# A change to a kernel

A Trainium2 kernel in Tile for eight cores. Each change is traced through the code before it is run; then its result is given, and at the end why.

## The reference

~~~python
import numpy as np
import jax
import jax.numpy as jnp
def _softmax(x, axis=-1):
    return jax.nn.softmax(x, axis=axis)
def _gelu(x):
    return jax.nn.gelu(x, approximate=True)
def _silu(x):
    return jax.nn.silu(x)
def _sigmoid(x):
    return jax.nn.sigmoid(x)
def _layernorm(x, axis=-1, eps=1e-5):
    m = jnp.mean(x, axis=axis, keepdims=True)
    v = jnp.var(x, axis=axis, keepdims=True)
    return (x - m) / jnp.sqrt(v + eps)
def _scatter_add(tgt, idx, src, axis=0):
    return tgt.at[idx].add(src)
def _segment_sum(src, seg, n):
    return jax.ops.segment_sum(src, seg, n)
kernel_name = 'mk_adj_resnorm_d1_adj_1024_4cbaf3'
def setup_float32(seed: int = 0):
    np.random.seed(seed)
    _w = jnp.asarray
    def _rec_inputs():
        import jax
        import jax.numpy as jnp
        _gk = jax.random.key(0)
        x = -0.0002928 + 1 * jax.random.normal(jax.random.fold_in(_gk, 1), (4096, 1024), jnp.float32)
        _w = (1.0 + jnp.arange(4096, dtype=jnp.float32)) ** -0.5
        _w = _w / _w.mean()
        _pij = jnp.clip(0.0078125 * _w[:, None] * _w[None, :], 0.0, 1.0)
        _a = jax.random.uniform(jax.random.fold_in(_gk, 2), (4096, 4096)) < _pij
        _af = _a.astype(jnp.float32)
        adj = _af
        return x, adj
    x, adj = _rec_inputs()
    def _L0_gnn_setup():
        import jax, jax.numpy as jnp
        import numpy as np
        N = 4096
        D_IN = 1024
        H = 16
        DH = D_IN // H
        ALPHA = 0.2
        MASK_VAL = -65500.0
        key = jax.random.key(0)
        ks = jax.random.split(key, 7)
        x = jax.random.normal(ks[0], (N, D_IN), dtype=jnp.float32)
        adj = jax.random.randint(ks[1], (N, N), 0, 2).astype(jnp.float32)
        s = 1.0 / np.sqrt(D_IN)
        W_seq = jax.random.normal(ks[2], (D_IN, D_IN), dtype=jnp.float32) * s
        a1 = jax.random.normal(ks[3], (DH,), dtype=jnp.float32) / np.sqrt(DH)
        a2 = jax.random.normal(ks[4], (DH,), dtype=jnp.float32) / np.sqrt(DH)
        W_out = jax.random.normal(ks[5], (D_IN, D_IN), dtype=jnp.float32) * s
        b_out = jax.random.normal(ks[6], (D_IN,), dtype=jnp.float32) * 0.01
        return {'x': x, 'adj': adj, 'W_seq': W_seq, 'a1': a1, 'a2': a2, 'W_out': W_out, 'b_out': b_out}
    _L0_gnn_all = _L0_gnn_setup()
    _L0_gnn_in = {k: v for k, v in _L0_gnn_all.items() if k in ('W_seq', 'a1', 'a2', 'W_out', 'b_out', )}
    del _L0_gnn_all
    return {
        "x": x,
        "adj": adj,
        "L0_gnn_W_seq": _L0_gnn_in["W_seq"],
        "L0_gnn_a1": _L0_gnn_in["a1"],
        "L0_gnn_a2": _L0_gnn_in["a2"],
        "L0_gnn_W_out": _L0_gnn_in["W_out"],
        "L0_gnn_b_out": _L0_gnn_in["b_out"],
    }
def reference_float32(x, adj, L0_gnn_W_seq, L0_gnn_a1, L0_gnn_a2, L0_gnn_W_out, L0_gnn_b_out):
    import jax
    import jax.numpy as jnp
    def _L0_gnn_ref(x, adj, W_seq, a1, a2, W_out, b_out):
        import jax, jax.numpy as jnp
        import numpy as np
        N = 4096
        D_IN = 1024
        H = 16
        DH = D_IN // H
        ALPHA = 0.2
        MASK_VAL = -65500.0
        seq = (x @ W_seq).reshape(N, H, DH)
        score1 = jnp.einsum('nhd,d->hn', seq, a1)
        score2 = jnp.einsum('nhd,d->hn', seq, a2)
        scores = score1[:, :, None] + score2[:, None, :]
        scores = jax.nn.leaky_relu(scores, negative_slope=ALPHA)
        scores = scores + (1.0 - adj)[None, :, :] * MASK_VAL
        attn = jax.nn.softmax(scores, axis=-1)
        hidden = jnp.einsum('hij,jhd->ihd', attn, seq).reshape(N, D_IN)
        hidden = hidden @ W_out + b_out
        return jax.nn.elu(hidden)
    x = _layernorm(x + _L0_gnn_ref(x, adj, L0_gnn_W_seq, L0_gnn_a1, L0_gnn_a2, L0_gnn_W_out, L0_gnn_b_out), axis=-1)
    return x
_drawn_inputs = setup_float32
def setup_float32(seed=0):
    import zlib
    import numpy as np
    out = dict(_drawn_inputs(seed))
    spreads = {}
    factors = {'L0_gnn_b_out': 6.155}
    for name, (base, spread) in spreads.items():
        noise = np.random.default_rng([zlib.crc32(name.encode()), seed]).standard_normal(out[name].shape)
        drawn = base * np.exp(spread * noise) if base else spread * noise
        out[name] = jnp.asarray(drawn.astype(out[name].dtype))
    for name, factor in factors.items():
        out[name] = (out[name] * factor).astype(out[name].dtype)
    return out
def setup_inputs():
    return {k: jnp.asarray(v).astype(jnp.bfloat16) for k, v in setup_float32(0).items()}
def reference(**inputs):
    out = reference_float32(**{k: v.astype(jnp.float32) for k, v in inputs.items()})
    return jax.tree.map(lambda v: v.astype(jnp.bfloat16), out)
~~~

## The kernel

This version passes the check below.

~~~python
from contextlib import ExitStack
from concourse import bass, mybir
from concourse import replica_groups as RG
from concourse.libnrt import PhysicalAddress, get_dma_mask_from_physical
from concourse.masks import make_identity
A = mybir.ActivationFunctionType
O = mybir.AluOpType
AX = mybir.AxisListType
BF = mybir.dt.bfloat16
F32 = mybir.dt.float32
P = 128
H = 16
DH = 64
E1 = 65
NG = 4
HG = H // NG
VW = HG * E1
GW = 4 * (VW + HG) + 2 * (VW + HG)
def input_shard_spec():
    return {"adj": (("core_a", "core_b", "hbm"), None)}
def kernel(tc, ins, outs):
    nc = tc.nc
    x, adj = ins["x"], ins["adj"]
    wseq, wout = ins["L0_gnn_W_seq"], ins["L0_gnn_W_out"]
    a1, a2, bout = ins["L0_gnn_a1"], ins["L0_gnn_a2"], ins["L0_gnn_b_out"]
    out = outs[0]
    groups = [list(range(8))]
    es = ExitStack()
    with es:
        keep = es.enter_context(tc.sbuf_pool(name="keep", bufs=1))
        ident = keep.tile([P, P], BF, name="ident")
        make_identity(nc, ident[:])
        xs = keep.tile([P, 4, 1024], BF, name="xs")
        ones = keep.tile([1, P], BF, name="ones")
        R16 = keep.tile([P, 4, H], BF, name="R16")
        s1k = keep.tile([P, 4, H], F32, name="s1k")
        Wa = keep.tile([P, NG, 8, 8], BF, name="Wa")
        hidT = keep.tile([P, 8, 512], BF, name="hidT")
        adjD = keep.tile([P, 4, 5, 512], BF, name="adjD")
        adjX = keep.tile([P, 4, 3, 512], BF, name="adjX")
        An = keep.tile([P, 4, 4, 3, P], BF, name="An")
        Vs = [keep.tile([P, 8, GW], BF, name=f"V{g}") for g in range(NG)]
        rpool = es.enter_context(tc.sbuf_pool(name="rpool", bufs=3))
        psR = es.enter_context(tc.psum_pool(name="psR", bufs=1))
        nc.vector.memset(ones[:], 1.0)
        def vviews(g):
            full = Vs[g][:]
            V = full[:, :, 0:4 * VW].rearrange("p r (t h e) -> p r t h e", t=4, e=E1)
            o = 4 * VW
            C = full[:, :, o:o + 4 * HG].rearrange("p r (t h) -> p r t h", t=4)
            o += 4 * HG
            nC = full[:, :, o:o + 2 * HG].rearrange("p r (t h) -> p r t h", t=2)
            o += 2 * HG
            Vp = full[:, :, o:o + 2 * VW].rearrange("p r (t h e) -> p r t h e", t=2, e=E1)
            return V, C, nC, Vp
        def make_R(h):
            pr = psR.tile([P, 512], F32, name="pr")
            for t in range(4):
                nc.tensor.matmul(pr[:, t * P:(t + 1) * P], R16[:, t, h:h + 1].broadcast_to([P, P]), ident[:], start=True, stop=True)
            rb = rpool.tile([P, 512], BF, name="rb")
            nc.scalar.copy(rb[:], pr[:])
            return rb
        with (
            tc.sbuf_pool(name="pre", bufs=1) as pre,
            tc.sbuf_pool(name="prem", bufs=1) as prem,
            tc.psum_pool(name="psT", bufs=3) as psT,
            tc.psum_pool(name="psS", bufs=3) as psS,
            tc.psum_pool(name="psW", bufs=1) as psW,
        ):
            stg = [pre.tile([P, 4, 5, P], BF, name=f"stg{q}") for q in range(4)]
            W = pre.tile([P, NG, 8, 256], BF, name="W")
            abd = pre.tile([P, 2, 2], BF, name="abd")
            Bf = pre.tile([P, 4, H], F32, name="Bf")
            xT = hidT
            WT = adjD[:].rearrange("p q j i -> p (q j i)")[:, 0:8192].rearrange("p (c k) -> p c k", c=8)
            wv = wseq.rearrange("(k p) c -> p k c", p=P)
            pid = nc.sync.partition_id()
            for g in (0, 1, 2):
                nc.scalar.dma_start(out=W[:, g], in_=wv[:, :, g * 256:(g + 1) * 256])
            nc.vector.memset(abd[:], 0.0)
            for w, aw in ((0, a1), (1, a2)):
                for hh in range(2):
                    nc.gpsimd.dma_start(out=abd[hh * DH:(hh + 1) * DH, hh, w:w + 1], in_=aw[:, None])
            for t in range(0, 4, 2):
                nc.sync.dma_start(out=xs[:, t:t + 2, :], in_=x[bass.ds(pid * 512 + t * P, 2 * P), :].rearrange("(t p) c -> p t c", p=P))
            nc.sync.dma_start(out=W[:, 3], in_=wv[:, :, 768:1024])
            adv = adj.rearrange("(t p) (q c) -> p t q c", p=P, q=4)
            def load_adj(q):
                st = stg[q]
                nc.sync.dma_start(out=An[:, :, q, 0:2, :].rearrange("p t j c -> p t (j c)"), in_=adv[:, :, q, 0:256])
                nc.sync.dma_start(out=st[:, :, 0:2, :].rearrange("p t j c -> p t (j c)"), in_=adv[:, :, q, 256:512])
                nc.sync.dma_start(out=An[:, :, q, 2, :], in_=adv[:, :, q, 512:640])
                nc.sync.dma_start(out=st[:, :, 2:5, :].rearrange("p t j c -> p t (j c)"), in_=adv[:, :, q, 640:1024])
            for q in range(4):
                load_adj(q)
            flip = [0]
            def pcopy(dst, src):
                flip[0] ^= 1
                if flip[0]:
                    nc.scalar.copy(dst, src)
                else:
                    nc.vector.tensor_copy(dst, src)
            psw = psW.tile([P, 8, 8, 4], F32, name="psw")
            def make_Wa(g):
                for c2 in range(2):
                    pt = psT.tile([P, 8, P], BF, name="pt")
                    for k in range(8):
                        nc.tensor.transpose(pt[:, k, :], W[:, g, k, c2 * P:(c2 + 1) * P], ident[:])
                    c = g * 2 + c2
                    pcopy(WT[:, c, :].rearrange("p (k j) -> p k j", k=8), pt[:])
                    for k in range(8):
                        nc.tensor.matmul(psw[:, k, c, :], WT[:, c, k * P:(k + 1) * P], abd[:].rearrange("p a b -> p (a b)"), start=True, stop=True)
                nc.vector.tensor_copy(Wa[:, g], psw[:, :, 2 * g:2 * g + 2, :].rearrange("p k c j -> p k (c j)"))
            Bp = pre.tile([P, 2, H], F32, name="Bp")
            mines = []
            def scores(g):
                pssc = psS.tile([P, 4, HG, 2], F32, name="ps")
                for t in range(4):
                    for k in range(8):
                        nc.tensor.matmul(pssc[:, t].rearrange("p h w -> p (h w)"), xT[:, k, t * P:(t + 1) * P], Wa[:, g, k, :], start=(k == 0), stop=(k == 7))
                s1v = pssc[:, :, :, 0]
                s2v = pssc[:, :, :, 1]
                hs = slice(g * HG, (g + 1) * HG)
                mine = prem.tile([P, GW], BF, name=f"mine{g % 2}")
                Vm = mine[:, 0:4 * VW].rearrange("p (t h e) -> p t h e", t=4, e=E1)
                o = 4 * VW
                Cm = mine[:, o:o + 4 * HG].rearrange("p (t h) -> p t h", t=4)
                o += 4 * HG
                nCm = mine[:, o:o + 2 * HG].rearrange("p (t h) -> p t h", t=2)
                o += 2 * HG
                Vp = mine[:, o:o + 2 * VW].rearrange("p (t h e) -> p t h e", t=2, e=E1)
                nc.scalar.activation(Bf[:, :, hs], s2v, A.Exp)
                nc.scalar.activation(Bp[:, :, hs], s2v[:, 0:2], A.Exp, scale=0.2)
                nc.scalar.activation(Cm, s2v, A.Exp, scale=-0.8)
                nc.scalar.copy(Vm[:, :, :, DH], Bf[:, :, hs])
                nc.scalar.copy(Vp[:, :, :, DH], Bp[:, :, hs])
                nc.gpsimd.tensor_scalar(nCm, Cm[:, 0:2, :], -1.0, None, op0=O.mult)
                nc.scalar.activation(R16[:, :, hs], s1v, A.Exp, scale=0.8)
                nc.scalar.copy(s1k[:, :, hs], s1v)
                return mine, Vm, Vp, hs
            make_Wa(0)
            for t in range(4):
                pt = psT.tile([P, 8, P], BF, name="pt")
                for k in range(8):
                    nc.tensor.transpose(pt[:, k, :], xs[:, t, k * P:(k + 1) * P], ident[:])
                pcopy(xT[:, :, t * P:(t + 1) * P], pt[:])
            def adjT(q):
                st = stg[q]
                for dst, src, n in ((adjD[:, q, 0:2], st[:, :, 0:2, :], 2), (adjD[:, q, 2:4], st[:, :, 2:4, :], 2),
                                    (adjD[:, q, 4:5], st[:, :, 4:5, :], 1), (adjX[:, q, 0:2], An[:, :, q, 0:2, :], 2),
                                    (adjX[:, q, 2:3], An[:, :, q, 2:3, :], 1)):
                    pt = psT.tile([P, 2, 4, P], BF, name="pt")
                    for jj in range(n):
                        for t in range(4):
                            nc.tensor.transpose(pt[:, jj, t, :], src[:, t, jj, :], ident[:])
                    pcopy(dst.rearrange("p a (t i) -> p a t i", t=4), pt[:, 0:n])
            rbs = {}
            incs = []
            with tc.collective(replica_groups=groups, shared_outs=[v[:] for v in Vs], sems=NG) as cc:
                for g in range(NG):
                    if g == 1:
                        for g1 in range(1, NG):
                            make_Wa(g1)
                        for q in range(2):
                            adjT(q)
                        rbs[0] = make_R(0)
                        rbs[1] = make_R(1)
                    mine, Vm, Vp, hs = scores(g)
                    for th in range(2):
                        ps = psS.tile([P, 2, HG, DH], F32, name="ps")
                        for t2 in range(2):
                            t = th * 2 + t2
                            for k in range(8):
                                nc.tensor.matmul(
                                    ps[:, t2].rearrange("p h e -> p (h e)"), xT[:, k, t * P:(t + 1) * P],
                                    W[:, g, k, :], start=(k == 0), stop=(k == 7))
                        tsl = slice(th * 2, th * 2 + 2)
                        nc.vector.tensor_tensor(
                            Vm[:, tsl, :, 0:DH], ps[:], Bf[:, tsl, hs, None].broadcast_to([P, 2, HG, DH]), op=O.mult)
                        if th == 0:
                            nc.vector.tensor_tensor(
                                Vp[:, :, :, 0:DH], ps[:], Bp[:, :, hs, None].broadcast_to([P, 2, HG, DH]), op=O.mult)
                    incs.append(cc.remote_dma_broadcast_einops(Vs[g][:], mine[:], remote_sem=cc.sems[g], repeat="R p f -> S p R f"))
                    if g == 1:
                        for q in range(2, 4):
                            adjT(q)
                for g in range(NG):
                    cc.wait_inc(cc.sems[g], incs[g], acquire=[Vs[g][:]])
        with (
            tc.sbuf_pool(name="work", bufs=4, reuse_waits="tile") as work,
            tc.sbuf_pool(name="xw", bufs=6, reuse_waits="tile") as xw,
            tc.psum_pool(name="psA", bufs=2, reuse_waits="tile") as psA,
            tc.psum_pool(name="psX", bufs=3, reuse_waits="tile") as psX,
            tc.psum_pool(name="psH", bufs=2, reuse_waits="tile") as psH,
        ):
            for h in range(H):
                g, hh = divmod(h, HG)
                V, C, nC, Vp = vviews(g)
                rb = rbs[h] if h in rbs else make_R(h)
                dg = work.tile([P, 4, P], BF, name="dg")
                nc.vector.tensor_tensor(dg[:], rb[:].rearrange("p (t i) -> p t i", t=4), ident[:, None, :].broadcast_to([P, 4, P]), op=O.mult)
                acc = psA.tile([P, 4, E1], F32, name="acc")
                state = {"n": 0}
                total = 44 * 4
                def mm(stat, mov):
                    for ib in range(4):
                        n = state["n"]
                        state["n"] += 1
                        nc.tensor.matmul(acc[:, ib, :], stat[:, ib * P:(ib + 1) * P], mov, start=(n == 0), stop=(n == total - 1))
                late = []
                for q in range(4):
                    xt = []
                    for xi, (r, t) in enumerate(((2 * q, 0), (2 * q, 1), (2 * q + 1, 0))):
                        rm = psX.tile([P, 512], F32, name="rm")
                        for ib in range(4):
                            nc.tensor.matmul(rm[:, ib * P:(ib + 1) * P], An[:, ib, q, xi, :], dg[:, ib, :], start=True, stop=True)
                        Tx = xw.tile([P, 512], BF, name="Tx")
                        nc.scalar.activation(Tx[:], rm[:], A.Relu, bias=nC[:, r, t, hh:hh + 1])
                        xt.append((Tx, r, t, xi))
                    T = work.tile([P, 5, 512], BF, name="T")
                    dj = ((2 * q + 1, 2), (2 * q + 1, 3), (2 * q, 2), (2 * q, 3), (2 * q + 1, 1))
                    slots = (3, 4, 0, 1, 2)
                    for (r, t), s in zip(dj, slots):
                        nc.vector.tensor_scalar(T[:, s, :], rb[:], C[:, r, t, hh:hh + 1], None, op0=O.max)
                        if s == 4:
                            nc.gpsimd.tensor_tensor(T[:, 3:5], T[:, 3:5], adjD[:, q, 3:5], op=O.mult)
                    nc.vector.tensor_tensor(T[:, 0:3], T[:, 0:3], adjD[:, q, 0:3], op=O.mult)
                    for Tx, r, t, xi in xt:
                        mm(adjX[:, q, xi, :], Vp[:, r, t, hh, :])
                    for r, t, s in ((2 * q, 2, 0), (2 * q, 3, 1), (2 * q + 1, 1, 2)):
                        mm(T[:, s, :], V[:, r, t, hh, :])
                    for Tx, r, t, xi in xt:
                        mm(Tx[:], V[:, r, t, hh, :])
                    for a in late:
                        mm(*a)
                    late = [(T[:, s, :], V[:, 2 * q + 1, t, hh, :]) for t, s in ((2, 3), (3, 4))]
                for a in late:
                    mm(*a)
                rec = work.tile([P, 4], F32, name="rec")
                nc.vector.reciprocal(rec[:], acc[:, :, DH])
                if h % 2 == 0:
                    hid = work.tile([P, 4, 2, DH], BF, name="hid")
                for ib in range(4):
                    nc.scalar.activation(hid[:, ib, h % 2, :], acc[:, ib, 0:DH], A.Copy, scale=rec[:, ib:ib + 1])
                if h % 2 == 1:
                    ph = psH.tile([P, 4, P], BF, name="ph")
                    for ib in range(4):
                        nc.tensor.transpose(ph[:, ib, :], hid[:, ib].rearrange("p a e -> p (a e)"), ident[:])
                    nc.scalar.copy(hidT[:, h // 2, :], ph[:].rearrange("p t i -> p (t i)"))
        with (
            tc.sbuf_pool(name="tail", bufs=2) as tail,
            tc.psum_pool(name="psO", bufs=2) as psO,
        ):
            bo = tail.tile([1, 1024], BF, name="bo")
            nc.sync.dma_start(out=bo[:], in_=bout[None, :])
            wo = Vs[0][:].rearrange("p r f -> p (r f)")[:, 0:8192].rearrange("p (k c) -> p k c", k=8)
            nc.sync.dma_start(out=wo, in_=wout.rearrange("(k p) c -> p k c", p=P))
            ob = adjX[:].rearrange("p q j i -> p (q j i)")[:, 0:4096].rearrange("p (t c) -> p t c", t=4)
            Gs = [Vs[g][:].rearrange("p r f -> p (r f)")[:, 0:8192].rearrange("p (r c) -> p r c", r=8) for g in (1, 2, 3)]
            Gs.append(adjD[:].rearrange("p q j i -> p (q j i)")[:, 0:8192].rearrange("p (r c) -> p r c", r=8))
            mh = tail.tile([P, 1], F32, name="mh")
            nc.gpsimd.memset(mh[:], -0.5)
            for ib in range(4):
                po = psO.tile([P, 2, 512], F32, name="po")
                for c in range(2):
                    nc.tensor.matmul(po[:, c, :], ones[:], bo[:, c * 512:(c + 1) * 512], start=True, stop=False)
                    for k in range(8):
                        nc.tensor.matmul(po[:, c, :], hidT[:, k, ib * P:(ib + 1) * P], wo[:, k, c * 512:(c + 1) * 512], start=False, stop=(k == 7))
                pof = po[:].rearrange("p a b -> p (a b)")
                ex = tail.tile([P, 1024], BF, name="ex")
                z = tail.tile([P, 1024], F32, name="z")
                st = tail.tile([P, 2, 6], F32, name="st")
                mv_ = tail.tile([P, 2], F32, name="mv_")
                sd = tail.tile([P, 1], F32, name="sd")
                rs = tail.tile([P, 1], F32, name="rs")
                nm = tail.tile([P, 1], F32, name="nm")
                nc.scalar.activation(ex[:], pof, A.Exp)
                nc.vector.scalar_tensor_tensor(z[:], pof, 0.0, xs[:, ib, :], op0=O.max, op1=O.add)
                nc.vector.scalar_tensor_tensor(z[:], ex[:], 1.0, z[:], op0=O.min, op1=O.add)
                for c in range(2):
                    nc.vector.bn_stats(out=st[:, c, :], in_=z[:, c * 512:(c + 1) * 512])
                nc.vector.bn_aggr(out=mv_[:], in_=st[:])
                nc.vector.tensor_scalar(sd[:], mv_[:, 1:2], 1e-5, None, op0=O.add)
                nc.gpsimd.tensor_tensor(rs[:], sd[:], mh[:], op=O.pow)
                nc.vector.scalar_tensor_tensor(nm[:], mv_[:, 0:1], -1.0, rs[:], op0=O.mult, op1=O.mult)
                nc.scalar.activation(ob[:, ib, :], z[:], A.Identity, scale=rs[:], bias=nm[:])
            ov = out.rearrange("(r t p) c -> p r t c", p=P, t=4)
            with tc.collective(replica_groups=groups, shared_outs=Gs, sems=4) as cc:
                for arm in tc.SwitchCoreId([mybir.EngineType.Pool], n=128):
                    rank = arm.logical % 8
                    base = arm.logical - rank
                    tgt = RG.logical_to_physical_core_id(base, arm.node_id_4)
                    pa = PhysicalAddress.from_phys(tgt, node_id=arm.node_id_4)
                    if rank == 0:
                        cc.wait_entry_barrier(synchronizes=Gs)
                        tot = 0
                        for r in range(1, 8):
                            src = RG.logical_to_physical_core_id(base + r, arm.node_id_4)
                            tot += get_dma_mask_from_physical(src, tgt).bit_count()
                        for ib in range(4):
                            cc.wait_inc(cc.sems[ib], tot, acquire=[Gs[ib]])
                    else:
                        mask = get_dma_mask_from_physical(arm.pa.phys, tgt)
                        for ib in range(4):
                            cc.remote_dma(Gs[ib][:, rank, :], ob[:, ib, :], remote_sem=cc.sems[ib], pid=pa.pnc, routing_id=pa.rid, dma_engine_mask=mask)
            n = 0
            for ib in range(4):
                for r in range(8):
                    src = ob[:, ib, :] if r == 0 else Gs[ib][:, r, :]
                    (nc.sync if n % 2 == 0 else nc.scalar).dma_start(out=ov[:, r, ib, :], in_=src)
                    n += 1
~~~

## The check

Each version is built for the chip and then run in the instruction-level simulator with its race detector on. The run must end, and the outputs must be finite and agree with the reference within bounds. A version can fail by a data race, a semaphore race, a deadlock, NaN or inf, wrong values, a read of memory that it has not written, or a refusal by the build. The simulator fills memory that was never written with NaN and refuses most reads of bytes that still belong to an earlier tile. Tile gives a tile its slot at its first write; tiles of one tag take their slots in the order in which the code first writes them, while other ready work may be reordered; a deadlock over slots is found when the kernel is built. The race detector takes semaphore waits and drains, with what follows from them, as order. Queue order serves between TensorE's matmuls and transposes, except in the row-tile case below; on another engine it does not order a compute instruction's write after an earlier compute instruction's read, whatever the distance. It also counts as data races, when nothing orders them, two engines on one PSUM bank and 32-partition quadrant, reads included; two matmuls from different row tiles of one tiling mode into one bank and quadrant; and two Pool instructions in which different Q7 cores both read or both write the same 16 partitions, the cores being counted from each operand's start partition. A wait on an engine's compute instruction covers its earlier compute instructions. Most reads of SBUF or PSUM bytes last written under another tensor's name are refused, padding included.

## Change 1, to the kernel above

~~~diff
--- before.py
+++ after.py
@@ -30,18 +30,35 @@
         keep = es.enter_context(tc.sbuf_pool(name="keep", bufs=1))
         ident = keep.tile([P, P], BF, name="ident")
         make_identity(nc, ident[:])
-        xs = keep.tile([P, 4, 1024], BF, name="xs")
         ones = keep.tile([1, P], BF, name="ones")
         R16 = keep.tile([P, 4, H], BF, name="R16")
         s1k = keep.tile([P, 4, H], F32, name="s1k")
+        Bf = keep.tile([P, 4, H], F32, name="Bf")
+        Bp = keep.tile([P, 2, H], F32, name="Bp")
+        abd = keep.tile([P, 2, 2], BF, name="abd")
         Wa = keep.tile([P, NG, 8, 8], BF, name="Wa")
         hidT = keep.tile([P, 8, 512], BF, name="hidT")
         adjD = keep.tile([P, 4, 5, 512], BF, name="adjD")
         adjX = keep.tile([P, 4, 3, 512], BF, name="adjX")
         An = keep.tile([P, 4, 4, 3, P], BF, name="An")
         Vs = [keep.tile([P, 8, GW], BF, name=f"V{g}") for g in range(NG)]
+        Vf = [v[:].rearrange("p r f -> p (r f)") for v in Vs]
+        W = Vf[3][:, 0:8192].rearrange("p (g k c) -> p g k c", g=NG, k=8)
+        stg = [Vf[3][:, 8192:10752]] + [Vf[2][:, i * 2560:(i + 1) * 2560] for i in range(3)]
+        stg = [v.rearrange("p (t j c) -> p t j c", t=4, j=5) for v in stg]
+        xs = Vf[2][:, 7680:11776].rearrange("p (t c) -> p t c", t=4)
         rpool = es.enter_context(tc.sbuf_pool(name="rpool", bufs=3))
-        psR = es.enter_context(tc.psum_pool(name="psR", bufs=1))
+        body = ExitStack()
+        prem = body.enter_context(tc.sbuf_pool(name="prem", bufs=1))
+        work = body.enter_context(tc.sbuf_pool(name="work", bufs=4, reuse_waits="tile"))
+        xw = body.enter_context(tc.sbuf_pool(name="xw", bufs=6, reuse_waits="tile"))
+        psA = body.enter_context(tc.psum_pool(name="psA", bufs=2, reuse_waits="tile"))
+        psX = body.enter_context(tc.psum_pool(name="psX", bufs=6, reuse_waits="tile"))
+        def bank():
+            px = psX.tile([P, 512], F32, name="px")
+            return px[:]
+        def bbank():
+            return bank().bitcast(BF).rearrange("p (k c) -> p k c", k=8)
         nc.vector.memset(ones[:], 1.0)
         def vviews(g):
             full = Vs[g][:]
@@ -54,33 +71,23 @@
             Vp = full[:, :, o:o + 2 * VW].rearrange("p r (t h e) -> p r t h e", t=2, e=E1)
             return V, C, nC, Vp
         def make_R(h):
-            pr = psR.tile([P, 512], F32, name="pr")
+            pr = bank()
             for t in range(4):
                 nc.tensor.matmul(pr[:, t * P:(t + 1) * P], R16[:, t, h:h + 1].broadcast_to([P, P]), ident[:], start=True, stop=True)
             rb = rpool.tile([P, 512], BF, name="rb")
             nc.scalar.copy(rb[:], pr[:])
             return rb
-        with (
-            tc.sbuf_pool(name="pre", bufs=1) as pre,
-            tc.sbuf_pool(name="prem", bufs=1) as prem,
-            tc.psum_pool(name="psT", bufs=3) as psT,
-            tc.psum_pool(name="psS", bufs=3) as psS,
-            tc.psum_pool(name="psW", bufs=1) as psW,
-        ):
-            stg = [pre.tile([P, 4, 5, P], BF, name=f"stg{q}") for q in range(4)]
-            W = pre.tile([P, NG, 8, 256], BF, name="W")
-            abd = pre.tile([P, 2, 2], BF, name="abd")
-            Bf = pre.tile([P, 4, H], F32, name="Bf")
+        with body:
             xT = hidT
             WT = adjD[:].rearrange("p q j i -> p (q j i)")[:, 0:8192].rearrange("p (c k) -> p c k", c=8)
             wv = wseq.rearrange("(k p) c -> p k c", p=P)
             pid = nc.sync.partition_id()
-            for g in (0, 1, 2):
-                nc.scalar.dma_start(out=W[:, g], in_=wv[:, :, g * 256:(g + 1) * 256])
             nc.vector.memset(abd[:], 0.0)
             for w, aw in ((0, a1), (1, a2)):
                 for hh in range(2):
-                    nc.gpsimd.dma_start(out=abd[hh * DH:(hh + 1) * DH, hh, w:w + 1], in_=aw[:, None])
+                    nc.scalar.dma_start(out=abd[hh * DH:(hh + 1) * DH, hh, w:w + 1], in_=aw[:, None])
+            for g in (0, 1, 2):
+                nc.scalar.dma_start(out=W[:, g], in_=wv[:, :, g * 256:(g + 1) * 256])
             for t in range(0, 4, 2):
                 nc.sync.dma_start(out=xs[:, t:t + 2, :], in_=x[bass.ds(pid * 512 + t * P, 2 * P), :].rearrange("(t p) c -> p t c", p=P))
             nc.sync.dma_start(out=W[:, 3], in_=wv[:, :, 768:1024])
@@ -100,28 +107,26 @@
                     nc.scalar.copy(dst, src)
                 else:
                     nc.vector.tensor_copy(dst, src)
-            psw = psW.tile([P, 8, 8, 4], F32, name="psw")
             def make_Wa(g):
+                psw = bank()[:, 0:64].rearrange("p (k c j) -> p k c j", k=8, c=2)
                 for c2 in range(2):
-                    pt = psT.tile([P, 8, P], BF, name="pt")
+                    pt = bbank()
                     for k in range(8):
                         nc.tensor.transpose(pt[:, k, :], W[:, g, k, c2 * P:(c2 + 1) * P], ident[:])
                     c = g * 2 + c2
-                    pcopy(WT[:, c, :].rearrange("p (k j) -> p k j", k=8), pt[:])
+                    pcopy(WT[:, c, :].rearrange("p (k j) -> p k j", k=8), pt)
                     for k in range(8):
-                        nc.tensor.matmul(psw[:, k, c, :], WT[:, c, k * P:(k + 1) * P], abd[:].rearrange("p a b -> p (a b)"), start=True, stop=True)
-                nc.vector.tensor_copy(Wa[:, g], psw[:, :, 2 * g:2 * g + 2, :].rearrange("p k c j -> p k (c j)"))
-            Bp = pre.tile([P, 2, H], F32, name="Bp")
-            mines = []
+                        nc.tensor.matmul(psw[:, k, c2, :], WT[:, c, k * P:(k + 1) * P], abd[:].rearrange("p a b -> p (a b)"), start=True, stop=True)
+                nc.vector.tensor_copy(Wa[:, g], psw.rearrange("p k c j -> p k (c j)"))
             def scores(g):
-                pssc = psS.tile([P, 4, HG, 2], F32, name="ps")
+                pssc = bank()[:, 0:32].rearrange("p (t h w) -> p t h w", t=4, w=2)
                 for t in range(4):
                     for k in range(8):
                         nc.tensor.matmul(pssc[:, t].rearrange("p h w -> p (h w)"), xT[:, k, t * P:(t + 1) * P], Wa[:, g, k, :], start=(k == 0), stop=(k == 7))
                 s1v = pssc[:, :, :, 0]
                 s2v = pssc[:, :, :, 1]
                 hs = slice(g * HG, (g + 1) * HG)
-                mine = prem.tile([P, GW], BF, name=f"mine{g % 2}")
+                mine = prem.tile([P, GW], BF, name=f"mine{g}")
                 Vm = mine[:, 0:4 * VW].rearrange("p (t h e) -> p t h e", t=4, e=E1)
                 o = 4 * VW
                 Cm = mine[:, o:o + 4 * HG].rearrange("p (t h) -> p t h", t=4)
@@ -140,60 +145,42 @@
                 return mine, Vm, Vp, hs
             make_Wa(0)
             for t in range(4):
-                pt = psT.tile([P, 8, P], BF, name="pt")
+                pt = bbank()
                 for k in range(8):
                     nc.tensor.transpose(pt[:, k, :], xs[:, t, k * P:(k + 1) * P], ident[:])
-                pcopy(xT[:, :, t * P:(t + 1) * P], pt[:])
+                pcopy(xT[:, :, t * P:(t + 1) * P], pt)
             def adjT(q):
                 st = stg[q]
                 for dst, src, n in ((adjD[:, q, 0:2], st[:, :, 0:2, :], 2), (adjD[:, q, 2:4], st[:, :, 2:4, :], 2),
                                     (adjD[:, q, 4:5], st[:, :, 4:5, :], 1), (adjX[:, q, 0:2], An[:, :, q, 0:2, :], 2),
                                     (adjX[:, q, 2:3], An[:, :, q, 2:3, :], 1)):
-                    pt = psT.tile([P, 2, 4, P], BF, name="pt")
+                    pt = bbank().rearrange("p (a t) c -> p a t c", a=2)
                     for jj in range(n):
                         for t in range(4):
                             nc.tensor.transpose(pt[:, jj, t, :], src[:, t, jj, :], ident[:])
                     pcopy(dst.rearrange("p a (t i) -> p a t i", t=4), pt[:, 0:n])
             rbs = {}
-            incs = []
-            with tc.collective(replica_groups=groups, shared_outs=[v[:] for v in Vs], sems=NG) as cc:
-                for g in range(NG):
-                    if g == 1:
-                        for g1 in range(1, NG):
-                            make_Wa(g1)
-                        for q in range(2):
-                            adjT(q)
-                        rbs[0] = make_R(0)
-                        rbs[1] = make_R(1)
-                    mine, Vm, Vp, hs = scores(g)
-                    for th in range(2):
-                        ps = psS.tile([P, 2, HG, DH], F32, name="ps")
-                        for t2 in range(2):
-                            t = th * 2 + t2
-                            for k in range(8):
-                                nc.tensor.matmul(
-                                    ps[:, t2].rearrange("p h e -> p (h e)"), xT[:, k, t * P:(t + 1) * P],
-                                    W[:, g, k, :], start=(k == 0), stop=(k == 7))
-                        tsl = slice(th * 2, th * 2 + 2)
+            def seqV(g, cc, i):
+                mine, Vm, Vp, hs = scores(g)
+                for th in range(2):
+                    ps = bank().rearrange("p (t h e) -> p t h e", t=2, e=DH)
+                    for t2 in range(2):
+                        t = th * 2 + t2
+                        for k in range(8):
+                            nc.tensor.matmul(
+                                ps[:, t2].rearrange("p h e -> p (h e)"), xT[:, k, t * P:(t + 1) * P],
+                                W[:, g, k, :], start=(k == 0), stop=(k == 7))
+                    tsl = slice(th * 2, th * 2 + 2)
+                    nc.vector.tensor_tensor(
+                        Vm[:, tsl, :, 0:DH], ps, Bf[:, tsl, hs, None].broadcast_to([P, 2, HG, DH]), op=O.mult)
+                    if th == 0:
                         nc.vector.tensor_tensor(
-                            Vm[:, tsl, :, 0:DH], ps[:], Bf[:, tsl, hs, None].broadcast_to([P, 2, HG, DH]), op=O.mult)
-                        if th == 0:
-                            nc.vector.tensor_tensor(
-                                Vp[:, :, :, 0:DH], ps[:], Bp[:, :, hs, None].broadcast_to([P, 2, HG, DH]), op=O.mult)
-                    incs.append(cc.remote_dma_broadcast_einops(Vs[g][:], mine[:], remote_sem=cc.sems[g], repeat="R p f -> S p R f"))
-                    if g == 1:
-                        for q in range(2, 4):
-                            adjT(q)
-                for g in range(NG):
-                    cc.wait_inc(cc.sems[g], incs[g], acquire=[Vs[g][:]])
-        with (
-            tc.sbuf_pool(name="work", bufs=4, reuse_waits="tile") as work,
-            tc.sbuf_pool(name="xw", bufs=6, reuse_waits="tile") as xw,
-            tc.psum_pool(name="psA", bufs=2, reuse_waits="tile") as psA,
-            tc.psum_pool(name="psX", bufs=3, reuse_waits="tile") as psX,
-            tc.psum_pool(name="psH", bufs=2, reuse_waits="tile") as psH,
-        ):
-            for h in range(H):
+                            Vp[:, :, :, 0:DH], ps, Bp[:, :, hs, None].broadcast_to([P, 2, HG, DH]), op=O.mult)
+                return mine
+            def send(cc, i, g, mine):
+                return cc.remote_dma_broadcast_einops(Vs[g][:], mine[:], remote_sem=cc.sems[i], repeat="R p f -> S p R f")
+            hids = [None]
+            def head(h):
                 g, hh = divmod(h, HG)
                 V, C, nC, Vp = vviews(g)
                 rb = rbs[h] if h in rbs else make_R(h)
@@ -211,11 +198,11 @@
                 for q in range(4):
                     xt = []
                     for xi, (r, t) in enumerate(((2 * q, 0), (2 * q, 1), (2 * q + 1, 0))):
-                        rm = psX.tile([P, 512], F32, name="rm")
+                        rm = bank()
                         for ib in range(4):
                             nc.tensor.matmul(rm[:, ib * P:(ib + 1) * P], An[:, ib, q, xi, :], dg[:, ib, :], start=True, stop=True)
                         Tx = xw.tile([P, 512], BF, name="Tx")
-                        nc.scalar.activation(Tx[:], rm[:], A.Relu, bias=nC[:, r, t, hh:hh + 1])
+                        nc.scalar.activation(Tx[:], rm, A.Relu, bias=nC[:, r, t, hh:hh + 1])
                         xt.append((Tx, r, t, xi))
                     T = work.tile([P, 5, 512], BF, name="T")
                     dj = ((2 * q + 1, 2), (2 * q + 1, 3), (2 * q, 2), (2 * q, 3), (2 * q + 1, 1))
@@ -239,14 +226,38 @@
                 rec = work.tile([P, 4], F32, name="rec")
                 nc.vector.reciprocal(rec[:], acc[:, :, DH])
                 if h % 2 == 0:
-                    hid = work.tile([P, 4, 2, DH], BF, name="hid")
+                    hids[0] = work.tile([P, 4, 2, DH], BF, name="hid")
+                hid = hids[0]
                 for ib in range(4):
                     nc.scalar.activation(hid[:, ib, h % 2, :], acc[:, ib, 0:DH], A.Copy, scale=rec[:, ib:ib + 1])
                 if h % 2 == 1:
-                    ph = psH.tile([P, 4, P], BF, name="ph")
+                    ph = bbank()
                     for ib in range(4):
                         nc.tensor.transpose(ph[:, ib, :], hid[:, ib].rearrange("p a e -> p (a e)"), ident[:])
-                    nc.scalar.copy(hidT[:, h // 2, :], ph[:].rearrange("p t i -> p (t i)"))
+                    nc.scalar.copy(hidT[:, h // 2, :], ph[:, 0:4].rearrange("p t i -> p (t i)"))
+            with tc.collective(replica_groups=groups, shared_outs=[v[:] for v in Vs[0:2]], sems=2) as cc:
+                i0 = send(cc, 0, 0, seqV(0, cc, 0))
+                for g in range(1, NG):
+                    make_Wa(g)
+                adjT(0)
+                adjT(1)
+                rbs[0] = make_R(0)
+                i1 = send(cc, 1, 1, seqV(1, cc, 1))
+                cc.wait_inc(cc.sems[0], i0, acquire=[Vs[0][:]])
+                cc.wait_inc(cc.sems[1], i1, acquire=[Vs[1][:]])
+            adjT(2)
+            adjT(3)
+            head(0)
+            m2 = seqV(2, None, 0)
+            m3 = seqV(3, None, 0)
+            head(1)
+            with tc.collective(replica_groups=groups, shared_outs=[v[:] for v in Vs[2:4]], sems=2) as cc:
+                i0 = send(cc, 0, 2, m2)
+                i1 = send(cc, 1, 3, m3)
+                cc.wait_inc(cc.sems[0], i0, acquire=[Vs[2][:]])
+                cc.wait_inc(cc.sems[1], i1, acquire=[Vs[3][:]])
+            for h in range(2, H):
+                head(h)
         with (
             tc.sbuf_pool(name="tail", bufs=2) as tail,
             tc.psum_pool(name="psO", bufs=2) as psO,
@@ -258,6 +269,8 @@
             ob = adjX[:].rearrange("p q j i -> p (q j i)")[:, 0:4096].rearrange("p (t c) -> p t c", t=4)
             Gs = [Vs[g][:].rearrange("p r f -> p (r f)")[:, 0:8192].rearrange("p (r c) -> p r c", r=8) for g in (1, 2, 3)]
             Gs.append(adjD[:].rearrange("p q j i -> p (q j i)")[:, 0:8192].rearrange("p (r c) -> p r c", r=8))
+            xs = tail.tile([P, 4, 1024], BF, name="xs")
+            nc.sync.dma_start(out=xs[:], in_=x[bass.ds(pid * 512, 512), :].rearrange("(t p) c -> p t c", p=P))
             mh = tail.tile([P, 1], F32, name="mh")
             nc.gpsimd.memset(mh[:], -0.5)
             for ib in range(4):
~~~

### Trace

**Step 1, the diff in order.**
- `keep`: the tile `xs` goes. `Bf`, `Bp`, `abd` enter. `W` and `stg[0]` become views of V3; `stg[1..3]` and `xs` become views of V2.
- Pools: psR, psT, psS, psW, psH go. psA has 2 slots and psX 6, tag `px`. prem, work and xw open early on `body`.
- `bank()` and `bbank()` hand out a px slot, the second bitcast to bf16.
- abd loads move from the gpsimd queue to the scalar queue.
- `make_Wa`: psw is one bank slice per g, indexed `c2`.
- `scores`: pssc is a bank slice; mine has four tags.
- `seqV`, `send`, `head` become functions. Collective one carries V0 and V1; head 0, seqV 2, seqV 3, head 1 follow; collective two carries V2 and V3.
- Tail: `xs` is a new tile, reloaded from `x`.

**Step 2, bounds of the views.** VW = 4·65 = 260 and GW = 4·264 + 2·264 = 1584, so each V has 8·1584 = 12672 elements per partition. W takes 0:8192 of V3 and stg[0] takes 8192:10752, with 4·5·128 = 2560. In V2, stg[1..3] take 0:7680 and xs 7680:11776. Everything is disjoint and inside 12672. W as `(g k c)` gives c = 256, matching `wv[:, :, g*256:...]`.

**Step 3, SBUF bytes per partition.** keep: ident 256, ones 256, R16 128, s1k 256, Bf 256, Bp 128, abd 32 padded, Wa 512, hidT 8192, adjD 20480, adjX 12288, An 12288, four V 101376; together 156448. rpool adds 3072: 159520. prem 4·3168 = 12672: 172192. work 4·(1024 + 5120 + 32 + 1024) = 28800: 200992. xw 6144: 207136. The Trainium skill (SBUF) leaves about 208 KiB, so about 5,700 bytes remain. In the tail, 2·(8416 + 8192) = 33216 over 159520 is 192736. Both fit.

**Step 4, PSUM.** acc is 260 fp32, 1040 bytes, one bank; two of them. px is 2048 bytes, six banks. The sum is exactly 8. psO takes 4 after `body` has closed.

**Step 5, can px slots deadlock?** In `make_Wa`, psw is requested first, but its first write follows that of the first pt: order pt0, psw, pt1. psw frees after its final `tensor_copy`, which needs pt1, so at most three are needed together out of six. In `head`, each rm frees after its Relu into Tx. Tx has six slots, three per q, freed by `mm(Tx[:], ...)` in the same q. For q = 0, 1, 2, 3 no rm consumer needs a later px. T has four slots, and `late` holds one previous T. No cycle.

**Step 6, accumulation bits in shared banks.** psw has `start=True, stop=True` on every four-column write, and clearing bits leaves data. pssc runs t = 0, k = 0..7 to the end before t = 1, whose start clears only the bits of finished sums. ps does likewise for t2. The acc bank belongs to psA alone: n = 0 clears, and ib = 1..3 overwrite on clear bits. The count per q is 9 now and 2 late: 11·4 = 44, times 4 is 176 = total.

**Step 7, the bf16 transposes.** `[P,512]` fp32 bitcast gives 1024 bf16, rearranged to [8,128]. Each run is 128 elements, even and word aligned, which the Trainium skill (PSUM) requires for elements to land at their own address. adjT with n = 1 reads only `pt[:, 0:n]`; ph reads 0:4, all written. Name stays px on both sides.

**Step 8, is xT overwritten while seqV still needs it?** xT = hidT. head(0) has h % 2 == 0, so it writes only hid. seqV(2) and seqV(3) then read xT. head(1) is the first to reach `nc.scalar.copy(hidT[:, h // 2, :], ...)`, after both in code, same tile, so the write-after-read is tracked. WT in adjD is last read in make_Wa(3), before adjT(0).

**Step 9, does a remote write land on W, stg or xs still in use?** Collective one shares only `Vs[0:2]`, which hold no staging. V2 readers: the xs transposes, adjT(1), adjT(2), adjT(3). V3 readers: make_Wa 0..3, adjT(0), seqV 0..3. All precede the second `tc.collective`, whose shared_outs are V2 and V3. A peer may be faster, so its entry barrier must cover these reads. The barrier is inside the builder's collective and not printed. The declaration names the very tiles that alias the staging.

**Step 10, who fills V before each head?** Heads 0 and 1 have g = 0 and read V0 only, acquired by `cc.wait_inc(cc.sems[0], i0, acquire=[Vs[0][:]])`. Heads 4..7 read V1, heads 8..15 V2 and V3, acquired before `for h in range(2, H)`. The broadcast covers all 1584 columns of 8 rows; mine has every column written: 64 + 1 of each E1, C, nC, Vp.

**Step 11, semaphores.** Collective one uses two with one broadcast each; collective two again two, indices 0 and 1, counts i0 and i1 rebound after the earlier waits. Each sem has one wait, met by its own broadcast. If physical semaphores recur, the separation rests on the unprinted barrier.

**Step 12, source lifetimes.** m2 and m3 have their own tags mine2 and mine3, one slot each, never rewritten, so the sends may trail head(1) safely. rb: rbs[0] is used in head(0); head(1) makes its own from R16 columns 0..3, written by scores(0).

**Step 13, remaining operands.** The abd loads are bf16 to bf16, so a cast is not involved and the scalar queue is legal; memset precedes on the same tile. No gpsimd instruction takes a PSUM operand. Reused px slots have readers on Scalar or Vector, which Tile makes the next TensorE write wait for. The tail `xs` is loaded in full, 512 rows as t = 4, before the `scalar_tensor_tensor` reads; rebinding the name touches no closure. `pid` is a sync value used on a sync DMA; its survival across the collectives is the builder's affair.

**Step 14, weighing.** No certain fault was found. The riskiest access is the remote write into V2 and V3 over W, stg and xs; it is closed by `shared_outs=[v[:] for v in Vs[2:4]]` standing after seqV(3). Smaller residues are the reuse of semaphores between collectives and the late use of `pid`. The forecast is a pass.

Verdict before the run: it passes the check (chance of passing: 75 in 100).

### Result

The version passed the check.

## Why change 1 passed

A near version gave wrong values:

~~~text
AssertionError: relative error 5.520640e-02 > 2e-2
assert 0.05520639836959464 < 0.02
~~~

From that version to this one:

~~~diff
--- before.py
+++ after.py
@@ -250,6 +250,6 @@
             head(0)
             m2 = seqV(2, None, 0)
+            m3 = seqV(3, None, 0)
             head(1)
-            m3 = seqV(3, None, 0)
             with tc.collective(replica_groups=groups, shared_outs=[v[:] for v in Vs[2:4]], sems=2) as cc:
                 i0 = send(cc, 0, 2, m2)
~~~

The easiest place to break is the double use of one buffer: `xT = hidT`. `seqV(g, ...)` reads all eight chunks `xT[:, k, ...]`, both in `scores` and in the projection matmuls. The first odd head overwrites chunk 0 with `nc.scalar.copy(hidT[:, h // 2, :], ...)`, where h = 1 gives index 0. `head(0)` fills its half of `hid` and does not write `hidT`, so it may stand before the last two projections. In the passing version `m3 = seqV(3, None, 0)` precedes `head(1)`, and Tile keeps that write behind the earlier reads.

The near version moves only this line behind `head(1)`. `seqV(3)` then contracts 128 of the 1024 features against the attention output of heads 0 and 1. That spoils the scores and values of heads 12 to 15 on every core. Both accesses name the same tile and are ordered as written, so no race, unwritten read or stale owner is reported, only finite wrong numbers: relative error 5.52e-02 against 2e-2. V2 and V3 are not the cause, since both orders finish reading `W` before the second collective. The deciding rule is how Tile tracks dependencies: it preserves the written order of conflicting accesses and does not restore a value overwritten too early.

The trace in hindsight. Step 8 decided it: it named `head(1)` as the first writer of `hidT` and placed both remaining `seqV` calls before it, which is exactly the order the near version breaks. The recounts hold: 207136 bytes of SBUF with about 5,700 left, eight PSUM banks, 176 matmuls into `acc` per head.

Step 14 ranked the remote writes into V2 and V3 as riskiest and passed over the `hidT` order. Steps 9 and 11 rested on the entry barrier inside the collective, which is not printed, and step 13 left the late `pid` to the builder. The pass settles these doubts for the simulator only; a run on a chip was not run.

To carry over. When a change interleaves phases that share a buffer under two names, such as `xT = hidT`, find the first overwrite by the later phase and check that every remaining read of the old contents stands before it in the code. Dependency tracking keeps the written order of conflicting accesses even when that order computes the wrong thing.
